# A change to a kernel

A Trainium2 kernel in Tile for eight cores. Each change is traced through the code before it is run; then its result is given, and at the end why.

## The inputs

From the reference program:

~~~python
kernel_name = 'mk_flamingo_gated_d1_seqx_r2_639a69'
~~~

The reference program's inputs, by name, type and shape, before any split over the cores:

~~~text
x: bfloat16 [2, 1024, 2048]
ctx_4096: bfloat16 [2, 2048, 2048]
g_xattn: bfloat16 [1]
g_ffn: bfloat16 [1]
L0_xattn_x1_scale: bfloat16 [1]
L0_xattn_x1_zp: bfloat16 [1]
L0_xattn_x2_scale: bfloat16 [1]
L0_xattn_x2_zp: bfloat16 [1]
L0_ffn_weight: bfloat16 [2048, 2048]
~~~

## The kernel

This version passes the check below.

~~~python
import concourse.bass as bass
import concourse.tile as tile
from concourse import mybir
from concourse.libnrt import (
    PhysicalAddress,
    get_dma_mask_from_physical,
    logical_to_physical_core_id,
)
from concourse.masks import make_identity
BF = mybir.dt.bfloat16
FH = mybir.dt.float16
F32 = mybir.dt.float32
U16 = mybir.dt.uint16
ALU = mybir.AluOpType
ACTF = mybir.ActivationFunctionType
ET = mybir.EngineType
AX = mybir.AxisListType
GROUPS = [list(range(8))]
P = 128
D = 2048
KT = D // P
NB = 4
NW = D // NB
EPS = 1e-5
MAGIC = 1024.0
KB = 1024
def input_shard_spec():
    return {
        "x": ("core_a", ("core_b", "hbm"), None),
        "ctx_4096": ("core_a", "hbm", None),
    }
def kernel(tc, ins, outs):
    nc = tc.nc
    x_d = ins["x"][0]
    ctx_d = ins["ctx_4096"][0]
    w_d = ins["L0_ffn_weight"]
    out_rows = outs[0][:, :, :].rearrange("b s d -> (b s) d").rearrange(
        "(r m p) d -> p r m d", r=8, m=2
    )
    with (
        tc.tile_pool(name="cst", bufs=1) as cst,
        tc.tile_pool(name="q2p", bufs=1) as q2p,
        tc.tile_pool(name="twp", bufs=1) as twp,
        tc.tile_pool(name="wk", bufs=1) as wk,
        tc.tile_pool(name="sm", bufs=1) as sm,
        tc.tile_pool(name="ps", bufs=1, space=bass.MemoryType.PSUM) as ps,
    ):
        q2 = [
            [q2p.tile([P, D], FH, name=f"q2_{s}_{j}", offset=4 * KB * (s * 8 + j)) for j in range(8)]
            for s in range(2)
        ]
        wr = [twp.tile([P, D], BF, name=f"w{m}", offset=4 * m * KB) for m in range(2)]
        wg = [
            [twp.tile([P, D], BF, name=f"wg{m}{t}", offset=(8 + 8 * m + 4 * t) * KB) for t in range(2)]
            for m in range(2)
        ]
        q1 = [twp.tile([P, D], FH, name=f"q1_{m}", offset=(24 + 4 * m) * KB) for m in range(2)]
        tw_b = twp.tile([P, 8, D], FH, name="tw_b", offset=32 * KB)
        tw_t = wk.tile([P, D], FH, name="tw_t")
        xt = [wk.tile([P, D], BF, name=f"x{m}") for m in range(2)]
        x2 = [wk.tile([P, D], F32, name=f"x2_{m}") for m in range(2)]
        x1 = [wk.tile([P, D], BF, name=f"x1_{m}") for m in range(2)]
        q1T = [wk.tile([P, D], FH, name=f"q1T{m}", tag=f"qT{m}") for m in range(2)]
        tw_s = wk.tile([P, 512], U16, name="tw_s")
        tw_r = wk.tile([P, 8, 512], U16, name="tw_r")
        wev = sm.tile([1, 8, 2], F32, name="wev")
        scal = sm.tile([P, 6], BF, name="scal")
        def bank(i, dt=F32, w=NW, name="bk"):
            return ps.tile([P, w], dt, name=name, tag=f"b{i}", bufs=1)
        def small(name, w=1):
            return sm.tile([P, w], F32, name=name)
        names = [
            "L0_xattn_x1_scale",
            "L0_xattn_x1_zp",
            "L0_xattn_x2_scale",
            "L0_xattn_x2_zp",
            "g_xattn",
            "g_ffn",
        ]
        with tc.manual_schedule(engines={ET.PE, ET.DVE, ET.Activation, ET.Pool}):
            def load_x(m, parts, engs):
                w = D // parts
                for h in range(parts):
                    c = slice(h * w, (h + 1) * w)
                    engs[h % len(engs)].dma_start(out=xt[m][:, c], in_=x_d[m * P : (m + 1) * P, c])
            def load_ctx(j, eng=nc.sync):
                eng.dma_start(
                    out=q2[0][j][:].bitcast(BF), in_=ctx_d[j * P : (j + 1) * P, :]
                )
            def load_scalar(i, eng):
                eng.dma_start(out=scal[:, i : i + 1], in_=ins[names[i]][:].partition_broadcast(P))
            cin = [tw_r[:], wev[:], tw_b[:]]
            for j in range(8):
                cin.append(q2[1][j][:])
            cctx = tc.collective(replica_groups=GROUPS, shared_outs=cin, sems=12)
            cc = cctx.__enter__()
            for h in range(4):
                c = slice(h * 512, (h + 1) * 512)
                (nc.scalar if h == 1 else nc.sync).dma_start(out=xt[0][:, c], in_=x_d[0:P, c])
            for i in (2, 3):
                load_scalar(i, nc.scalar)
            for i in (0, 1):
                load_scalar(i, nc.gpsimd)
            nc.scalar.preload_act_table(ACTF.Tanh)
            load_ctx(0)
            load_ctx(1)
            nc.sync.dma_start(out=xt[1][:], in_=x_d[P : 2 * P, :])
            load_ctx(2)
            apid = nc.scalar.partition_id()
            wv0 = w_d[0:1024, :].rearrange("(i r j) d -> r j i d", i=4, r=8)
            wv1 = w_d[1024:2048, :].rearrange("(i r j) d -> r j i d", i=2, r=8)
            def load_w(m):
                src = (wv0, wv1)[m][bass.ds(apid, 1), :, :, :].rearrange("r j i d -> (r j) i d")
                nc.scalar.dma_start(out=wr[m][:], in_=src)
            zero = cst.tile([P, NW], BF, name="zero")
            nc.vector.memset(zero[:], 0.0)
            idh = cst.tile([P, P], FH, name="idh")
            make_identity(nc, idh[:])
            mhalf = cst.tile([P, 1], F32, name="mhalf")
            nc.gpsimd.memset(mhalf[:], -0.5)
            noff = cst.tile([P, 1], F32, name="noff")
            nc.gpsimd.memset(noff[:], -(MAGIC + 128.0))
            ones = cst.tile([P, P], F32, name="ones")
            nc.gpsimd.memset(ones[:], 1.0)
            for i in range(4, 6):
                load_scalar(i, nc.gpsimd)
            ppid = nc.tensor.partition_id()
            qoff = [((ppid + s) % 2) * 1024 for s in range(2)]
            def warm_up(n):
                warm = bank(7, name="warm")
                for _ in range(n):
                    nc.tensor.matmul(warm[:], lhsT=zero[:, 0:P], rhs=zero[:], start=True, stop=True)
            warm_up(20)
            lst = [sm.tile([P, 4, 6], F32, name=f"st{m}") for m in range(2)]
            def ln_stats(m, rng):
                for i in rng:
                    nc.vector.bn_stats(lst[m][:, i, :], xt[m][:, i * 512 : (i + 1) * 512])
            def ln_aggr(m):
                mv = small(f"mv{m}", 2)
                nc.vector.bn_aggr(mv[:], lst[m][:].rearrange("p a b -> p (a b)"))
                return mv
            def rstd_of(mv, tag):
                v = small(f"v{tag}")
                nc.vector.tensor_scalar(v[:], mv[:, 1:2], EPS, None, ALU.add)
                r = small(f"rs{tag}")
                nc.gpsimd.tensor_tensor(r[:], v[:], mhalf[:], ALU.pow)
                return r
            ln_stats(0, range(4))
            mv0 = ln_aggr(0)
            rs0 = rstd_of(mv0, "a0")
            sf = small("sf", 6)
            nc.vector.tensor_copy(sf[:, 0:4], scal[:, 0:4])
            s1, z1, s2, z2 = (sf[:, i : i + 1] for i in range(4))
            r12 = small("r12", 4)
            nc.vector.reciprocal(r12[:], sf[:, 0:4])
            r1, r2 = r12[:, 0:1], r12[:, 2:3]
            zb = small("zb", 4)
            nc.vector.tensor_scalar(zb[:], sf[:, 0:4], MAGIC, None, ALU.add)
            zb1, zb2 = zb[:, 1:2], zb[:, 3:4]
            nzb1 = small("nzb1")
            nc.vector.tensor_scalar(nzb1[:], zb1, -1.0, None, ALU.mult)
            c12 = small("c12")
            ncz = small("ncz")
            nc.vector.tensor_mul(c12[:], s1, s2)
            def ln_quant(m, mv, r):
                a = small(f"a{m}")
                nc.vector.tensor_mul(a[:], r[:], r1)
                nb = small(f"nb{m}")
                nc.vector.scalar_tensor_tensor(
                    nb[:], mv[:, 0:1], a[:], zb1, ALU.mult, ALU.subtract
                )
                nc.vector.tensor_scalar(q1[m][:], xt[m][:], a[:], nb[:], ALU.mult, ALU.subtract)
                nc.vector.tensor_scalar(
                    q1[m][:], q1[m][:], MAGIC, MAGIC + 255.0, ALU.max, ALU.min
                )
            def q1_tp(m, b):
                t = bank(4 + b, FH, 512, name=f"tq{m}{b}")
                def one(jj):
                    sl, j = divmod(b * 4 + jj, 8)
                    nc.tensor.transpose(
                        t[:, jj * P : (jj + 1) * P],
                        q1[m][:, bass.ds(qoff[sl] + j * P, P)],
                        idh[:],
                    )
                return [lambda jj=jj: one(jj) for jj in range(4)], t
            def q1_evac(m, b, t, act):
                d = q1T[m][:, b * 512 : (b + 1) * 512]
                if act:
                    nc.scalar.activation(d, t[:], ACTF.Identity, bias=nzb1[:])
                else:
                    nc.vector.tensor_scalar(d, t[:], nzb1[:], None, ALU.add)
            s1sum = small("s1sum", 2)
            def row_sum(m):
                nc.scalar.activation(
                    x1[0][:], q1[m][:], ACTF.Identity, bias=nzb1[:], accum_out=s1sum[:, m : m + 1]
                )
            HALF = (slice(0, 1024), slice(1024, 2048))
            ALL = slice(0, D)
            def passA(j, c=ALL):
                nc.scalar.activation(
                    q2[0][j][:, c], q2[0][j][:, c].bitcast(BF), ACTF.Identity, bias=zb2, scale=r2
                )
            def clip(j, c=ALL):
                nc.vector.tensor_scalar(
                    q2[0][j][:, c], q2[0][j][:, c], MAGIC, MAGIC + 255.0, ALU.max, ALU.min
                )
            acc1 = [[None] * NB for _ in range(2)]
            def mm1(m, n, s, j):
                kk = s * 8 + j
                first = acc1[m][n] is None
                if first:
                    acc1[m][n] = [bank(m * 4 + n, name=f"acc{m}{n}"), 0]
                a = acc1[m][n]
                a[1] += 1
                nc.tensor.matmul(
                    a[0][:],
                    lhsT=q1T[m][:, kk * P : (kk + 1) * P],
                    rhs=q2[s][j][:, n * NW : (n + 1) * NW],
                    start=first,
                    stop=(a[1] == KT),
                )
            def mm_tile(m, ns, s, j):
                for n in ns:
                    mm1(m, n, s, j)
            ALLN = (0, 1, 2, 3)
            def send(j):
                for arm in tc.SwitchCoreId([ET.Pool], n=256):
                    rank = arm.logical % 8
                    mine = logical_to_physical_core_id(arm.logical, arm.node_id_4)
                    ph = logical_to_physical_core_id(
                        arm.logical - rank + (rank ^ 1), arm.node_id_4
                    )
                    pa = PhysicalAddress.from_phys(ph, node_id=arm.node_id_4)
                    cc.remote_dma(
                        q2[1][j][:],
                        q2[0][j][:],
                        remote_sem=cc.sems[j],
                        pid=pa.pnc,
                        routing_id=pa.rid,
                        dma_engine_mask=get_dma_mask_from_physical(mine, ph),
                        local_sem=cc.sems[10],
                    )
                cc.wait_inc(cc.sems[j], 16, acquire=[q2[1][j][:]])
            def passA_dve(j, c=ALL):
                nc.vector.tensor_scalar(
                    q2[0][j][:, c], q2[0][j][:, c].bitcast(BF), r2, zb2, ALU.mult, ALU.add
                )
            def passA_pool(j, c=ALL):
                nc.gpsimd.tensor_scalar(
                    q2[0][j][:, c], q2[0][j][:, c].bitcast(BF), r2, zb2, ALU.mult, ALU.add
                )
            N01 = (0, 1)
            order1 = [(0, 0), (0, 1), (0, 2), (1, 0), (1, 1), (1, 2), (0, 3), (0, 4)]
            order1 += [(0, 5), (1, 3), (1, 4), (0, 6), (1, 5), (0, 7), (1, 6), (1, 7)]
            done1 = [0, 0]
            def m0_tiles(n):
                for _ in range(n):
                    mm_tile(0, ALLN, *order1[done1[0]])
                    done1[0] += 1
            def m1_tiles(n):
                for _ in range(n):
                    mm_tile(1, N01, *order1[done1[1]])
                    done1[1] += 1
            def weave(tp, m, ns):
                i = 0
                for f in tp:
                    f()
                    mm1(m, ns[i], *order1[done1[m]])
                    i = (i + 1) % len(ns)
                    done1[m] += i == 0
            passA(0)
            for h in HALF:
                passA_pool(1, h)
            ln_quant(0, mv0, rs0)
            clip(0)
            send(0)
            tps, tts = zip(*[q1_tp(0, b) for b in range(4)])
            for f in tps[0] + tps[1] + tps[2]:
                f()
            q1_evac(0, 0, tts[0], True)
            clip(1, HALF[0])
            q1_evac(0, 1, tts[1], False)
            ln_stats(1, (0,))
            clip(1, HALF[1])
            send(1)
            q1_evac(0, 2, tts[2], True)
            ln_stats(1, (1, 2))
            m0_tiles(1)
            passA(2, HALF[0])
            passA_pool(2, HALF[1])
            weave(tps[3], 0, ALLN)
            clip(2, HALF[0])
            clip(2, HALF[1])
            q1_evac(0, 3, tts[3], True)
            send(2)
            for j in (3, 4, 5):
                load_ctx(j, nc.gpsimd)
            ln_stats(1, (3,))
            mv1 = ln_aggr(1)
            rs1 = rstd_of(mv1, "a1")
            row_sum(0)
            load_w(0)
            ln_quant(1, mv1, rs1)
            m0_tiles(4)
            tps, tts = zip(*[q1_tp(1, b) for b in range(4)])
            for b in range(4):
                if b < 2:
                    for f in tps[b]:
                        f()
                else:
                    weave(tps[b], 1, N01)
                q1_evac(1, b, tts[b], b % 2 == 0)
            load_w(1)
            passA_dve(3)
            clip(3)
            send(3)
            load_ctx(6, nc.gpsimd)
            passA_dve(4)
            clip(4)
            send(4)
            load_ctx(7, nc.gpsimd)
            wsum = small("wsum", 2)
            nc.scalar.activation(x1[0][:], wr[0][:], ACTF.Abs, accum_out=wsum[:, 0:1])
            row_sum(1)
            nc.scalar.activation(x1[0][:], wr[1][:], ACTF.Abs, accum_out=wsum[:, 1:2])
            m1_tiles(2)
            m0_tiles(1)
            m1_tiles(1)
            m0_tiles(1)
            m1_tiles(1)
            id4 = idh[:].rearrange("p (j i) -> p j i", i=4)
            id2 = idh[:].rearrange("p (j i) -> p i j", i=2)
            pm = [cst.tile([P, 32], BF, name=f"pm{i}") for i in range(2)]
            em = [cst.tile([P, P], BF, name=f"em{i}") for i in range(2)]
            pf = cst.tile([P, 32], F32, name="pf")
            nc.gpsimd.tensor_scalar(
                em[0][:].rearrange("p (i j) -> p i j", i=2), id2, 2.0, 0.0, ALU.mult, ALU.add
            )
            nc.gpsimd.tensor_scalar(
                em[1][:].rearrange("p (i j) -> p i j", i=2), id2, -2.0, 0.0, ALU.mult, ALU.add
            )
            nc.vector.tensor_copy(pf[:], id4[:, :, 0])
            for i in range(1, 4):
                nc.vector.scalar_tensor_tensor(
                    pf[:], id4[:, :, i], float(4**i), pf[:], ALU.mult, ALU.add
                )
            for i, f in enumerate((1.0, 3.0)):
                nc.vector.tensor_scalar(pm[i][:], pf[:], f, None, ALU.mult)
            passA_dve(5)
            clip(5)
            send(5)
            ws_ps = bank(7, name="wsps")
            nc.tensor.matmul(ws_ps[0:1, 0:2], lhsT=ones[:, 0:1], rhs=wsum[:], start=True, stop=True)
            wl = sm.tile([1, 2], F32, name="wl")
            nc.scalar.copy(wl[:], ws_ps[0:1, 0:2])
            winc = cc.remote_dma_broadcast_einops(
                wev[:], wl[:], remote_sem=cc.sems[8], repeat="R p f -> S p R f"
            )
            cc.wait_inc(cc.sems[8], winc, acquire=[wev[:]])
            passA_dve(6)
            clip(6)
            send(6)
            tg = small("tg", 2)
            nc.vector.tensor_copy(sf[:, 4:6], scal[:, 4:6])
            nc.scalar.activation(tg[:], sf[:, 4:6], ACTF.Tanh)
            nc.vector.tensor_mul(c12[:], c12[:], tg[:, 0:1])
            nc.vector.scalar_tensor_tensor(ncz[:], c12[:], -1.0, zb2, ALU.mult, ALU.mult)
            xb = small("xb", 2)
            nc.vector.tensor_scalar(xb[:], s1sum[:], ncz[:], None, ALU.mult)
            passA_dve(7)
            clip(7)
            send(7)
            for m in range(2):
                nc.scalar.activation(
                    x2[m][:], xt[m][:], ACTF.Identity, bias=xb[:, m : m + 1]
                )
            m0_tiles(1)
            m1_tiles(1)
            m0_tiles(2)
            cmean = small("cmean")
            thr = small("thr", 2)
            wb_ps = bank(7, name="wbps")
            nc.tensor.matmul(
                wb_ps[:, 0:16],
                lhsT=ones[0:1, :],
                rhs=wev[:].rearrange("p a b -> p (a b)"),
                start=True,
                stop=True,
            )
            nc.vector.reduce_sum(cmean[:], wb_ps[:, 0:16], axis=AX.X)
            nc.vector.tensor_scalar(
                cmean[:], cmean[:], 1.0 / float(D * D), 1e-5, ALU.mult, ALU.max
            )
            nc.vector.tensor_scalar(thr[:, 0:1], cmean[:], 0.5, None, ALU.mult)
            nc.vector.tensor_scalar(thr[:, 1:2], cmean[:], -0.5, None, ALU.mult)
            for m in range(2):
                nc.vector.tensor_scalar(wg[m][0][:], wr[m][:], thr[:, 0:1], None, ALU.is_gt)
                nc.vector.tensor_scalar(wg[m][1][:], wr[m][:], thr[:, 1:2], None, ALU.is_lt)
            m0_tiles(3)
            m1_tiles(1)
            wp_ps = bank(6, name="wpps")
            for k in range(KT):
                for t in range(2):
                    nc.tensor.matmul(
                        wp_ps[:, k * 32 : (k + 1) * 32],
                        lhsT=wg[0][t][:, k * P : (k + 1) * P],
                        rhs=pm[t][:],
                        start=(t == 0),
                        stop=(t == 1),
                    )
            nc.scalar.copy(tw_s[:], wp_ps[:])
            tinc = cc.remote_dma_broadcast_einops(
                tw_r[:], tw_s[:], remote_sem=cc.sems[9], repeat="R p f -> S p R f"
            )
            cc.wait_inc(cc.sems[9], tinc, acquire=[tw_r[:]])
            for q in range(4):
                wt_ps = bank((7, 6)[q % 2], name=f"wtps{q % 2}")
                for k4 in range(4):
                    k = q * 4 + k4
                    for t in range(2):
                        nc.tensor.matmul(
                            wt_ps[:, k4 * P : (k4 + 1) * P],
                            lhsT=wg[1][t][:, k * P : (k + 1) * P],
                            rhs=em[t][:],
                            start=(t == 0),
                            stop=(t == 1),
                        )
                nc.scalar.copy(tw_t[:, q * 512 : (q + 1) * 512], wt_ps[:])
                if q < 2:
                    m0_tiles(1 if q == 0 else KT - done1[0])
                else:
                    m1_tiles(1)
            binc = cc.remote_dma_broadcast_einops(
                tw_b[:], tw_t[:], remote_sem=cc.sems[11], repeat="R p f -> S p R f"
            )
            cc.wait_inc(cc.sems[11], binc, acquire=[tw_b[:]])
            cc.wait_inc(
                cc.sems[10],
                128,
                acquire_for_writing=[q2[0][j][:] for j in range(8)],
                block_collective=True,
            )
            m1_tiles(KT - done1[1])
            cctx.__exit__(None, None, None)
            ssum = [small(f"ssum{m}", 8) for m in range(2)]
            nmu = [small(f"nmu{m}") for m in range(2)]
            for m, mv in enumerate((mv0, mv1)):
                nc.vector.tensor_scalar(nmu[m][:], mv[:, 0:1], -1.0, None, ALU.mult)
            sq = [wk.tile([P, NW], BF, name=f"sq{i}") for i in range(2)]
            mf = [wk.tile([P, 1024], BF, name=f"mf{i}") for i in range(2)]
            MOPS = (ALU.max, ALU.min)
            def evac1(m, n):
                c = slice(n * NW, (n + 1) * NW)
                nc.vector.scalar_tensor_tensor(
                    x1[m][:, c], acc1[m][n][0][:], c12[:], x2[m][:, c], ALU.mult, ALU.add,
                    accum_out=ssum[m][:, n : n + 1],
                )
                nc.scalar.activation(
                    sq[n % 2][:], x1[m][:, c], ACTF.Square, bias=nmu[m][:],
                    accum_out=ssum[m][:, 4 + n : 5 + n],
                )
                if n % 2 == 1:
                    for i, op in enumerate(MOPS):
                        h = slice((n // 2) * 512, (n // 2 + 1) * 512)
                        nc.vector.tensor_tensor(
                            mf[i][:, h], x1[m][:, (n - 1) * NW : n * NW], x1[m][:, c], op
                        )
            coef = [None, None]
            def ln2(m):
                mx = small(f"mx{m}", 2)
                for i, op in enumerate(MOPS):
                    f = mf[i]
                    nc.vector.tensor_tensor(f[:, 0:512], f[:, 0:512], f[:, 512:1024], op)
                for i, op in enumerate(MOPS):
                    f = mf[i]
                    nc.vector.tensor_tensor(f[:, 0:256], f[:, 0:256], f[:, 256:512], op)
                mv = small(f"mv2{m}", 2)
                mm = small(f"mm2{m}", 2)
                nc.vector.tensor_reduce(
                    mm[:], ssum[m][:].rearrange("p (a b) -> p a b", a=2), axis=AX.X, op=ALU.add
                )
                nc.vector.tensor_reduce(mx[:, 0:1], mf[0][:, 0:256], axis=AX.X, op=MOPS[0])
                nc.vector.tensor_scalar(mv[:], mm[:], 1.0 / D, None, ALU.mult)
                nc.vector.tensor_reduce(mx[:, 1:2], mf[1][:, 0:256], axis=AX.X, op=MOPS[1])
                dm = small(f"dm{m}")
                nc.vector.tensor_add(dm[:], mv[:, 0:1], nmu[m][:])
                nv = small(f"nv{m}")
                nc.vector.scalar_tensor_tensor(
                    nv[:], dm[:], dm[:], mv[:, 1:2], ALU.mult, ALU.subtract
                )
                v = small(f"vb{m}")
                nc.vector.tensor_scalar(v[:], nv[:], -1.0, EPS, ALU.mult, ALU.add)
                r = small(f"rsb{m}")
                nc.gpsimd.tensor_tensor(r[:], v[:], mhalf[:], ALU.pow)
                d = small(f"d{m}", 2)
                nc.vector.tensor_scalar(d[:], mx[:], mv[:, 0:1], None, ALU.subtract)
                am = small(f"am{m}")
                nc.vector.scalar_tensor_tensor(
                    am[:], d[:, 1:2], -1.0, d[:, 0:1], ALU.mult, ALU.max
                )
                nc.vector.tensor_scalar(am[:], am[:], r[:], 1e-5, ALU.mult, ALU.max)
                s = small(f"s2{m}")
                nc.vector.reciprocal(s[:], am[:])
                a = small(f"a2{m}")
                nc.vector.tensor_scalar(a[:], s[:], r[:], 127.0, ALU.mult, ALU.mult)
                b = small(f"b2{m}")
                nc.vector.tensor_scalar(b[:], mv[:, 0:1], a[:], -(MAGIC + 128.0), ALU.mult, ALU.add)
                q = wk.tile([P, D], FH, name=f"qa{m}")
                for h in range(2):
                    c = slice(h * 1024, (h + 1) * 1024)
                    nc.vector.tensor_scalar(q[:, c], x1[m][:, c], a[:], b[:], ALU.mult, ALU.subtract)
                    nc.vector.tensor_scalar(
                        q[:, c], q[:, c], MAGIC, MAGIC + 255.0, ALU.max, ALU.min
                    )
                coef[m] = small(f"cf{m}")
                nc.vector.tensor_scalar(
                    coef[m][:], am[:], cmean[:], 0.5 / 127.0, ALU.mult, ALU.mult
                )
                nc.vector.tensor_mul(coef[m][:], coef[m][:], tg[:, 1:2])
                return q
            aT = [None, None]
            def aT_transpose(m, q, banks):
                aT[m] = wk.tile([P, D], FH, name=f"aT{m}", tag=f"qT{m}")
                for b in range(4):
                    t = bank(banks[b], FH, 512, name=f"ta{m}{b}")
                    for jj in range(4):
                        kk = b * 4 + jj
                        nc.tensor.transpose(
                            t[:, jj * P : (jj + 1) * P], q[:, kk * P : (kk + 1) * P], idh[:]
                        )
                    d = aT[m][:, b * 512 : (b + 1) * 512]
                    if b % 2 == 0:
                        nc.scalar.activation(d, t[:], ACTF.Identity, bias=noff[:])
                    else:
                        nc.vector.tensor_scalar(d, t[:], noff[:], None, ALU.add)
            twf = [None] * NB
            def convert(n):
                twf[n] = twp.tile([P, KT, NW], FH, name=f"twf{n}", offset=16 * KB * n)
                for h in range(2):
                    i = 2 * n + h
                    o = twf[n][:, :, h * 256 : (h + 1) * 256].bitcast(U16).rearrange(
                        "p k (r j) -> p r k j", r=8
                    )
                    nc.vector.tensor_scalar(
                        o,
                        tw_r[:].rearrange("p r (k j) -> p r k j", j=32),
                        14 - 2 * i,
                        0xC000,
                        ALU.logical_shift_left,
                        ALU.bitwise_and,
                    )
            def tw_rhs(n, k, lo, hi):
                if n < 2:
                    return twf[n][:, k, lo:hi]
                c = k * P + (n - 2) * 64
                return tw_b[:, lo // 64 : hi // 64, c : c + 64]
            ots = {}
            def stage2(m, n, lo, hi, b):
                acc = bank(b, name=f"acc2_{b}")
                for k in range(KT):
                    nc.tensor.matmul(
                        acc[:, 0 : hi - lo],
                        lhsT=aT[m][:, k * P : (k + 1) * P],
                        rhs=tw_rhs(n, k, lo, hi),
                        start=(k == 0),
                        stop=(k == KT - 1),
                    )
                o = wk.tile([P, hi - lo], BF, name=f"o{m}{n}{lo}")
                c = slice(n * NW + lo, n * NW + hi)
                nc.vector.scalar_tensor_tensor(
                    o[:], acc[:, 0 : hi - lo], coef[m][:], x1[m][:, c], ALU.mult, ALU.add
                )
                ots[(m, n, lo)] = o
            for n in range(NB):
                evac1(0, n)
            convert(0)
            qa0 = ln2(0)
            for n in (2, 3):
                for i in range(KT):
                    mm1(1, n, *order1[i])
                    if n == 3 and i == 13:
                        aT_transpose(0, qa0, (0, 1, 2, 3))
            convert(1)
            evac1(1, 0)
            evac1(1, 1)
            evac1(1, 2)
            evac1(1, 3)
            stage2(0, 0, 0, NW, 2)
            qa1 = ln2(1)
            stage2(0, 1, 0, NW, 3)
            stage2(0, 2, 0, NW, 0)
            stage2(0, 3, 0, NW, 1)
            aT_transpose(1, qa1, (4, 5, 6, 7))
            stage2(1, 0, 0, NW, 2)
            stage2(1, 1, 0, NW, 3)
            stage2(1, 2, 0, 256, 6)
            stage2(1, 2, 256, NW, 1)
            stage2(1, 3, 0, 256, 7)
            stage2(1, 3, 256, 384, 0)
            stage2(1, 3, 384, NW, 2)
        order = [(0, n, 0, NW) for n in range(4)] + [(1, n, 0, NW) for n in range(2)]
        order += [(1, 2, 0, 256), (1, 2, 256, 512), (1, 3, 0, 256), (1, 3, 256, 384), (1, 3, 384, 512)]
        pid = nc.sync.partition_id()
        land = []
        off = 0
        for i, (m, n, lo, hi) in enumerate(order):
            land.append(q2p.tile([P, 8, hi - lo], BF, name=f"land{i}", offset=off))
            off += 16 * (hi - lo)
        with tc.collective(
            replica_groups=GROUPS, shared_outs=[L[:] for L in land], sems=len(order)
        ) as cc:
            for i, (m, n, lo, hi) in enumerate(order):
                L = land[i]
                o = ots[(m, n, lo)]
                for arm in tc.SwitchCoreId([ET.Pool], n=256):
                    rank = arm.logical % 8
                    base = arm.logical - rank
                    phys = [logical_to_physical_core_id(base + r, arm.node_id_4) for r in range(8)]
                    masks = [get_dma_mask_from_physical(phys[r], phys[0]) for r in range(8)]
                    if rank == 0:
                        if i == 0:
                            cc.wait_entry_barrier(synchronizes=[L[:]])
                        cc.wait_inc(
                            cc.sems[i],
                            sum(bin(masks[r]).count("1") for r in range(1, 8)),
                            acquire=[L[:]],
                        )
                    else:
                        pa = PhysicalAddress.from_phys(phys[0], node_id=arm.node_id_4)
                        cc.remote_dma(
                            L[:, rank, :],
                            o[:],
                            remote_sem=cc.sems[i],
                            pid=pa.pnc,
                            routing_id=pa.rid,
                            dma_engine_mask=masks[rank],
                        )
                cs = slice(n * NW + lo, n * NW + hi)
                nc.sync.dma_start(
                    out=out_rows[:, 1:8, m, cs], in_=L[:, 1:8, :], cond=(pid == 0)
                )
                nc.scalar.dma_start(out=out_rows[:, 0, m, cs], in_=o[:])
~~~

## The check

Each version is built for the chip and then run in the instruction-level simulator with its race detector on. The run must end, and the outputs must be finite and agree with the reference within bounds. A version can fail by a data race, a semaphore race, a deadlock, NaN or inf, wrong values, a read of memory that it has not written, or a refusal by the build. The simulator fills memory that was never written with NaN and refuses most reads of bytes that still belong to an earlier tile. Tile gives a tile its slot at its first write; tiles of one tag take their slots in the order in which the code first writes them, while other ready work may be reordered; a deadlock over slots is found when the kernel is built.

## Change 1, to the kernel above

~~~diff
--- before.py
+++ after.py
@@ -106,6 +106,7 @@
             load_ctx(1)
             nc.sync.dma_start(out=xt[1][:], in_=x_d[P : 2 * P, :])
             load_ctx(2)
+            load_ctx(3)
             apid = nc.scalar.partition_id()
             wv0 = w_d[0:1024, :].rearrange("(i r j) d -> r j i d", i=4, r=8)
             wv1 = w_d[1024:2048, :].rearrange("(i r j) d -> r j i d", i=2, r=8)
@@ -250,8 +251,8 @@
                     q2[0][j][:, c], q2[0][j][:, c].bitcast(BF), r2, zb2, ALU.mult, ALU.add
                 )
             N01 = (0, 1)
-            order1 = [(0, 0), (0, 1), (0, 2), (1, 0), (1, 1), (1, 2), (0, 3), (0, 4)]
-            order1 += [(0, 5), (1, 3), (1, 4), (0, 6), (1, 5), (0, 7), (1, 6), (1, 7)]
+            order1 = [(0, 0), (0, 1), (0, 2), (1, 0), (0, 3), (1, 1), (1, 2), (1, 3)]
+            order1 += [(0, 4), (0, 5), (1, 4), (0, 6), (1, 5), (0, 7), (1, 6), (1, 7)]
             done1 = [0, 0]
             def m0_tiles(n):
                 for _ in range(n):
@@ -274,60 +275,60 @@
             ln_quant(0, mv0, rs0)
             clip(0)
             send(0)
-            tps, tts = zip(*[q1_tp(0, b) for b in range(4)])
-            for f in tps[0] + tps[1] + tps[2]:
+            tp0, tt0 = zip(*[q1_tp(0, b) for b in range(4)])
+            for f in tp0[0] + tp0[2]:
                 f()
-            q1_evac(0, 0, tts[0], True)
+            q1_evac(0, 0, tt0[0], True)
             clip(1, HALF[0])
-            q1_evac(0, 1, tts[1], False)
+            q1_evac(0, 2, tt0[2], True)
             ln_stats(1, (0,))
             clip(1, HALF[1])
             send(1)
-            q1_evac(0, 2, tts[2], True)
-            ln_stats(1, (1, 2))
+            ln_stats(1, (1, 2, 3))
             m0_tiles(1)
             passA(2, HALF[0])
             passA_pool(2, HALF[1])
-            weave(tps[3], 0, ALLN)
+            weave(tp0[1], 0, ALLN)
             clip(2, HALF[0])
             clip(2, HALF[1])
-            q1_evac(0, 3, tts[3], True)
+            mv1 = ln_aggr(1)
+            passA(3, HALF[0])
+            passA_pool(3, HALF[1])
+            rs1 = rstd_of(mv1, "a1")
             send(2)
-            for j in (3, 4, 5):
-                load_ctx(j, nc.gpsimd)
-            ln_stats(1, (3,))
-            mv1 = ln_aggr(1)
-            rs1 = rstd_of(mv1, "a1")
+            q1_evac(0, 1, tt0[1], True)
+            clip(3, HALF[0])
+            clip(3, HALF[1])
             row_sum(0)
+            load_ctx(4, nc.gpsimd)
+            ln_quant(1, mv1, rs1)
+            send(3)
+            load_ctx(5, nc.gpsimd)
+            m0_tiles(3)
+            for f in tp0[3]:
+                f()
+            q1_evac(0, 3, tt0[3], True)
+            tp1, tt1 = zip(*[q1_tp(1, b) for b in range(4)])
+            weave(tp1[0], 0, ALLN)
+            q1_evac(1, 0, tt1[0], True)
             load_w(0)
-            ln_quant(1, mv1, rs1)
-            m0_tiles(4)
-            tps, tts = zip(*[q1_tp(1, b) for b in range(4)])
-            for b in range(4):
-                if b < 2:
-                    for f in tps[b]:
-                        f()
-                else:
-                    weave(tps[b], 1, N01)
-                q1_evac(1, b, tts[b], b % 2 == 0)
+            weave(tp1[2], 0, ALLN)
+            q1_evac(1, 2, tt1[2], False)
+            for b in (1, 3):
+                weave(tp1[b], 1, N01)
+                q1_evac(1, b, tt1[b], b == 1)
             load_w(1)
-            passA_dve(3)
-            clip(3)
-            send(3)
-            load_ctx(6, nc.gpsimd)
             passA_dve(4)
             clip(4)
             send(4)
-            load_ctx(7, nc.gpsimd)
+            for j in (6, 7):
+                load_ctx(j, nc.gpsimd)
+            row_sum(1)
             wsum = small("wsum", 2)
             nc.scalar.activation(x1[0][:], wr[0][:], ACTF.Abs, accum_out=wsum[:, 0:1])
-            row_sum(1)
             nc.scalar.activation(x1[0][:], wr[1][:], ACTF.Abs, accum_out=wsum[:, 1:2])
-            m1_tiles(2)
-            m0_tiles(1)
-            m1_tiles(1)
-            m0_tiles(1)
-            m1_tiles(1)
+            m1_tiles(3)
+            m0_tiles(2)
             id4 = idh[:].rearrange("p (j i) -> p j i", i=4)
             id2 = idh[:].rearrange("p (j i) -> p i j", i=2)
             pm = [cst.tile([P, 32], BF, name=f"pm{i}") for i in range(2)]
@@ -349,6 +350,8 @@
             passA_dve(5)
             clip(5)
             send(5)
+            m0_tiles(1)
+            m1_tiles(2)
             ws_ps = bank(7, name="wsps")
             nc.tensor.matmul(ws_ps[0:1, 0:2], lhsT=ones[:, 0:1], rhs=wsum[:], start=True, stop=True)
             wl = sm.tile([1, 2], F32, name="wl")
@@ -374,9 +377,9 @@
                 nc.scalar.activation(
                     x2[m][:], xt[m][:], ACTF.Identity, bias=xb[:, m : m + 1]
                 )
-            m0_tiles(1)
             m1_tiles(1)
             m0_tiles(2)
+            m1_tiles(1)
             cmean = small("cmean")
             thr = small("thr", 2)
             wb_ps = bank(7, name="wbps")
@@ -396,7 +399,7 @@
             for m in range(2):
                 nc.vector.tensor_scalar(wg[m][0][:], wr[m][:], thr[:, 0:1], None, ALU.is_gt)
                 nc.vector.tensor_scalar(wg[m][1][:], wr[m][:], thr[:, 1:2], None, ALU.is_lt)
-            m0_tiles(3)
+            m0_tiles(2)
             m1_tiles(1)
             wp_ps = bank(6, name="wpps")
             for k in range(KT):
~~~

### Trace

1. Hunks in order.
 - `load_ctx(3)` joins the sync queue, filling `q2[0][3]`.
 - `order1` is permuted: index 4 is now (0,3), 5 to 7 are (1,1), (1,2), (1,3), and 8 and 9 are (0,4), (0,5).
 - The large hunk renames `tps/tts` to `tp0/tt0` and `tp1/tt1`. It reorders the row-0 transposes (blocks 0, 2, 1, 3) and the row-1 transposes (0, 2, 1, 3). It moves ctx 3 to `passA`/`passA_pool` halves, moves `row_sum`, `load_ctx` and `load_w`, and weaves row 1 blocks 0 and 2 with m=0 and blocks 1 and 3 with m=1. It touches PSUM tags b0 to b7, `q1T`, `q2[0][2..7]` and `cc.sems[2..4]`.
 - Tile counts move: m0(1) and m1(2) come after `send(5)`, the m0 and m1 calls around `x2` change, and m0(3) becomes m0(2).

2. `load_ctx(3)`. The write is `out=q2[0][j][:].bitcast(BF)` with j=3. The first readers are `passA(3, HALF[0])` on Activation and `passA_pool(3, HALF[1])` on Pool. These cover columns 0:1024 and 1024:2048, then both clip halves follow on DVE, then `send(3)`. The old loads of 3, 4, 5 become 3 on sync and 4, 5 on gpsimd, with 6 and 7 after `send(4)`. Each j from 0 to 7 is loaded exactly once, so no buffer is left unwritten.

3. `order1` as a set: (0,0..7) and (1,0..7) each appear once across 16 entries. `stop=(a[1] == KT)` counts 16 and still holds for every accumulator.

4. Does an m=0 matmul read a block of `q1T[0]` before its evacuation, with PE in program order? Block b holds kk 4b to 4b+3.
 - Blocks 0 and 2 are evacuated first.
 - `m0_tiles(1)` is (0,0), kk=0, block 0.
 - `weave(tp0[1], 0, ALLN)` uses index 1 = (0,1), kk=1, block 0. Four transposes and four n values make one tile.
 - `m0_tiles(3)` uses indices 2, 3, 4 = (0,2), (1,0), (0,3): kk 2, 8, 3, in blocks 0 and 2.
 - The two row-1 weaves use indices 5 and 6 = (1,1), (1,2): kk 9 and 10, block 2.
 - The later `m0_tiles(2)` is (1,3), (0,4): kk 11 in block 2 and kk 4 in block 1, which `q1_evac(0, 1, tt0[1], True)` has written.
 All of these reads come after the writes in code, so no unwritten `q1T[0]` is met.

5. Is there a cycle through Pool in this stretch? Pool runs `passA_pool(2, HALF[1])`, `passA_pool(3, HALF[1])`, the `rs1` power, then `send(2)` and its `cc.wait_inc(cc.sems[j], 16, ...)`. `send(2)` needs `clip(2, ...)` on DVE, which precedes `ln_aggr(1)`. The `rs1` power needs the `xt[1]` statistics and `mhalf`, and `passA_pool(3)` needs the sync load and the earlier `r2` and `zb2`. Each partner core does the same before its own wait, so no core waits on something behind its own send. The chain closes on `clip(2, HALF[1])`.

6. PSUM tags. `bank(i)` is `tag=f"b{i}", bufs=1`, one slot per tag. `q1_tp(m, b)` uses `bank(4 + b)`. `mm1` uses `bank(m * 4 + n)`, created when `acc1[m][n] is None`.
 - m=0 accumulators occupy b0 to b3, apart from the `q1_tp` transpose tiles.
 - m=1, n=0 is b4; m=1, n=1 is b5.
 - `tq0` and `tq1` share b4 to b7, and `tq0{b}` precedes `tq1{b}` in each.
 For b4: `tq00`, evacuated, then `tq10`, evacuated by `q1_evac(1, 0, tt1[0], True)`, then acc10. For b6: `tq02`, then `tq12`, both evacuated before reuse. For b7: warm, `tq03`, `tq13`. These three sequences order cleanly.

7. b5 by hand. `tq01` is written in the first weave and read by `q1_evac(0, 1, tt0[1], True)`. Next comes `for b in (1, 3): weave(tp1[b], 1, N01)` with b=1. `tp1[1]` writes `tq11`, which is `bank(5)`. The weave body is `f()` then `mm1(m, ns[i], ...)`, with `ns = (0, 1)`.
 - Trip 0: a transpose writes `tq11` columns 0:128, and `tq11` takes slot b5. `mm1(1, 0, 0, 0)` creates acc10 in b4, which is free after `tq10` was evacuated.
 - Trip 1: a transpose writes `tq11` columns 128:256. `mm1(1, 1, 0, 0)` finds `acc1[1][1]` None and calls `bank(5, name="acc11")`. Its first write needs slot b5.
 - Trips 2 and 3 still hold transposes into `tq11`, and the reader `q1_evac(1, 1, tt1[1], True)` comes after the whole weave.

8. Could `acc11` already hold a slot, making trip 1 harmless? Every earlier matmul in the pass has m=0: `m0_tiles`, and the weaves with 0 and ALLN. No `m1_tiles` comes before the loop, so this is its first write. Could `tq11` be released before trip 1? Its accessors include the transposes of trips 2 and 3 and the evacuation over `t[:]`, the whole 512 columns. Its release therefore depends on PE instructions that come after the `acc11` matmul.

9. Could PE take the transposes first? The block is `tc.manual_schedule(engines={ET.PE, ...})`, so PE keeps the written order. Matmul `acc11` waits for the release of `tq11`, the release waits for the evacuation, and the evacuation waits for transposes 2 and 3, queued behind that matmul. The Trainium skill's tensor engine page lets only LDWEIGHTS be pulled ahead, with MATMULs in program order. This is a closed cycle. The printed old code wove only b=2 and 3 (b6, b7) with N01 (b4, b5), after b=0 and 1 had been evacuated. Taking b=1 into the m=1 weave lays the accumulator's tag over the live transpose tile.

10. The rest, briefly. For b=3, `tq13` in b7 would not overlap b4 or b5. m=0 count: 1+1+3+1+1 = 7, then 2, 1, 2, 2 make 14, one more in the q=0 trip, and `KT - done1[0]` takes the last at q=1. The m=1 calls are taken by `KT - done1[1]` at the end. No new operand is illegal: `passA_pool` works on SBUF only, and no `q2` growth occurs.

11. Weighing. The b5 cycle does not depend on timing or core, and it is met when slots are allocated, before any simulation. No fault that could come earlier was found in the load, send or ordering changes. The forecast is a slot deadlock found at the build, between `tq11` and `acc11` on tag b5.

Verdict before the run: it deadlocks (chance of passing: 3 in 100).

### Result

The version deadlocked.

~~~text
concourse.bass_interp.DeadlockException: Deadlock detected!
Tile acc11_1379 (needed by I-1380, InstMatmult from kernel.py::216) is waiting for a slot of tag 'b5' of pool 'ps' (bufs=1); all of that tag's slots are held by tq11_1353.
If the tiles on a line above must be live at the same time, raise bufs= for their tag or give some of them another tag.
Core 0, ins I-1381, InstMatmult from kernel.py::181 deadlocked waiting for instruction I-1380, InstMatmult from kernel.py::216 to start in instruction I-1381
Core 0, ins I-1382, InstMatmult from kernel.py::216 deadlocked waiting for instruction I-1381, InstMatmult from kernel.py::181 to start in instruction I-1382
Core 0, ins I-1383, InstMatmult from kernel.py::181 deadlocked waiting for instruction I-1382, InstMatmult from kernel.py::216 to start in instruction I-1383
Core 0, ins I-1383, InstMatmult from kernel.py::181 deadlocked waiting for instruction I-1381, InstMatmult from kernel.py::181 to start in instruction I-1383
Core 0, ins I-1384, InstMatmult from kernel.py::216 deadlocked waiting for instruction I-1380, InstMatmult from kernel.py::216 to start in instruction I-1384
Core 0, ins I-1384, InstMatmult from kernel.py::216 deadlocked waiting for instruction I-1383, InstMatmult from kernel.py::181 to start in instruction I-1384
Core 0, ins I-1385, InstActivation from kernel.py::190 deadlocked waiting for instruction I-1381, InstMatmult from kernel.py::181 to complete in instruction I-1385
Core 0, ins I-1385, InstActivation from kernel.py::190 deadlocked waiting for instruction I-1383, InstMatmult from kernel.py::181 to complete in instruction I-1385
Core 0, ins I-1387, InstMatmult from kernel.py::216 deadlocked waiting for instruction I-1382, InstMatmult from /opt
~~~

## Trying a fix

Steps 7 to 9 found it: I-1380 is the trip 1 matmul of acc11_1379, tq11_1353 holds b5, and I-1381 and I-1383 are the queued transposes that I-1385 awaits. Block 1 must be evacuated before m=1 starts; exchanging it with block 2 keeps every weave.

~~~diff
--- before.py
+++ after.py
@@ -313,9 +313,9 @@
             q1_evac(1, 0, tt1[0], True)
             load_w(0)
-            weave(tp1[2], 0, ALLN)
-            q1_evac(1, 2, tt1[2], False)
-            for b in (1, 3):
+            weave(tp1[1], 0, ALLN)
+            q1_evac(1, 1, tt1[1], False)
+            for b in (2, 3):
                 weave(tp1[b], 1, N01)
-                q1_evac(1, b, tt1[b], b == 1)
+                q1_evac(1, b, tt1[b], b == 2)
             load_w(1)
             passA_dve(4)
~~~

The m=1 weaves now hold tq12 and tq13 in b6 and b7, while acc10 and acc11 take b4 and b5 after tq10 and tq11 are evacuated. The first weave reads kk 0 and 1, the second kk 2 and 8; block 2 is evacuated between them. Tile counts stay the same, and every matmul is written after the clip or receive it needs. The remaining risk is a fault elsewhere in the reordered stretch that the build error hid. Chance of passing: 88 in 100.

The patched version passed the check.

The run confirms that exchanging blocks 1 and 2 of row 1 removes the deadlock and that nothing hidden behind it fails the check; the patched version was not run on a chip. It cures the fault and gives up the change's row-1 order 0, 2, 1, 3. "Block 1 must be evacuated before m=1 starts" is too strong: only `acc11` needs `b5` released. Transposing and evacuating block 1 unwoven before the m=1 weaves would also break this cycle; that was not run.

## Why change 1 failed

A tag with `bufs=1` has one slot, and a tile frees it only after its last accessor. `bank`, `q1_tp` and `mm1` give the tags, and the message confirms the rule. The older passing kernel was protected because it wove only blocks 2 and 3 with m=1, on `b6` and `b7`, after blocks 0 and 1 had been evacuated from `b4` and `b5`.

On a chip. The build stops while the instructions are being ordered, so no program exists and nothing reaches a chip.

The trace in hindsight. Right, by the right cause. Steps 7 to 9 decided it. Step 9 took PE's written order from `tc.manual_schedule`; the message confirms it.

Step 5 is false where it says Pool runs "`send(2)` and its `cc.wait_inc(cc.sems[j], 16, ...)`": by default that call executes nothing and holds no engine, and later accesses of `q2[1][j]` wait. Its finding of no Pool cycle is unaffected. Step 8 is false where it says "Every earlier matmul in the pass has m=0": trip 0 of the same weave has m=1. It writes `acc10`, so trip 1 is still the first write of `acc11`.

The m=0 count in step 10 recounts as 7, 9, 10, 12, 14, then 15 and 16. The patched version passed with the change's loads, sends, row-0 order and tile counts in place; the row-1 order 0, 2, 1, 3 is not shown by it.

To carry over. When transposes are woven with matmuls that first write an accumulator, compute both tags for every trip. With `bufs=1`, no tile may first be written while the tile that holds its tag's slot still has an access that comes later on the same in-order engine as that write, or one that waits for such a later instruction.
